# A change to a kernel

A Trainium2 kernel in raw Bass. Each change is traced through the code before it is run; then its result is given, and at the end why.

## The inputs

From the reference program:

~~~python
kernel_name = 'mk_dlrm_tower_d1_rec_r8_974bc6'
~~~

The reference program's inputs, by name, type and shape:

~~~text
dense_ctx: float32 [1024, 16]
ids: int32 [1024, 32]
tbl_0: float32 [125000, 64]
tbl_1: float32 [1000, 64]
tbl_2: float32 [1250, 64]
tbl_3: float32 [1000, 64]
tbl_4: float32 [1250, 64]
tbl_5: float32 [12500, 64]
tbl_6: float32 [1250, 64]
tbl_7: float32 [12500, 64]
tbl_8: float32 [1250, 64]
tbl_9: float32 [1000, 64]
tbl_10: float32 [1000, 64]
tbl_11: float32 [1000, 64]
tbl_12: float32 [1250, 64]
tbl_13: float32 [1250, 64]
tbl_14: float32 [125000, 64]
tbl_15: float32 [125000, 64]
tbl_16: float32 [12500, 64]
tbl_17: float32 [1000, 64]
tbl_18: float32 [12500, 64]
tbl_19: float32 [1000, 64]
tbl_20: float32 [1000, 64]
tbl_21: float32 [1000, 64]
tbl_22: float32 [1000, 64]
tbl_23: float32 [12500, 64]
tbl_24: float32 [12500, 64]
tbl_25: float32 [12500, 64]
tbl_26: float32 [1250, 64]
tbl_27: float32 [1250, 64]
tbl_28: float32 [1000, 64]
tbl_29: float32 [1250, 64]
tbl_30: float32 [1000, 64]
tbl_31: float32 [1250, 64]
W_top1: float32 [544, 512]
b_top1: float32 [512]
W_top2: float32 [512, 256]
b_top2: float32 [256]
W_top3: float32 [256, 1]
L0_rec_kernels: float32 [496, 64, 64]
~~~

## The kernel

This version passes the check below.

~~~python
from contextlib import ExitStack
import concourse.bass as bass
from concourse import mybir
SAMPLES, FEATURES, DIM = 1024, 32, 64
PAIRS = FEATURES * (FEATURES - 1) // 2
DENSE = 16
HIN, H1, H2 = FEATURES + PAIRS + DENSE, 512, 256
ROWS = 128
TILES = SAMPLES // ROWS
GF = 4
GROUPS = FEATURES // GF
GCOLS = GF * DIM
BANK = 512
BANK_PAIRS = BANK // DIM
UNIT_PAIRS = 16
UNIT_COLS = UNIT_PAIRS * DIM
Y_SLOTS = 3
T_SLOTS = 3
XT_SLOTS = 4
BLOCKS = 2
CHUNK_PAIRS = 16
CHUNK_COLS = CHUNK_PAIRS * DIM
CHUNKS = PAIRS // CHUNK_PAIRS
K_SLOTS = 3
K_AHEAD = 8
KB = -(-HIN // 128)
KLAST = HIN - (KB - 1) * 128
ACT_SHARE = 0.38
FOLD_MIN_PAIRS = 12
def first_pair(i):
    return i * (FEATURES - 1) - i * (i - 1) // 2
def plan_units():
    steps = []
    for r in range(GROUPS):
        g = GROUPS - 1 - r
        rows = [i for i in range(GF * g + GF - 1, GF * g - 1, -1) if i < FEATURES - 1]
        units, small = [], []
        def close():
            if small:
                p0 = first_pair(small[-1])
                units.append((p0, sum(FEATURES - 1 - i for i in small),
                              [(i, i + 1, FEATURES - 1 - i, first_pair(i) - p0) for i in reversed(small)]))
                small.clear()
        for i in rows:
            n = FEATURES - 1 - i
            if sum(FEATURES - 1 - k for k in small) + n > UNIT_PAIRS:
                close()
            if n <= UNIT_PAIRS:
                small.append(i)
            else:
                half = (n + 1) // 2
                units.append((first_pair(i), half, [(i, i + 1, half, 0)]))
                units.append((first_pair(i) + half, n - half, [(i, i + 1 + half, n - half, 0)]))
        close()
        steps.append(units)
    return steps
STEPS = plan_units()
UNITS = [(r, unit) for r, step in enumerate(STEPS) for unit in step]
UPT = len(UNITS)
assert UPT % Y_SLOTS == 0 and UPT % T_SLOTS == 0
FIRST_UNIT = [sum(len(s) for s in STEPS[:r]) for r in range(GROUPS)]
ACT_PAIRS = [round(unit[1] * ACT_SHARE) for _, unit in UNITS]
ACT_SUMS = [sum(1 for a in ACT_PAIRS[:u + 1] if a) for u in range(UPT)]
APT = ACT_SUMS[-1]
FOLDED = [u for u in range(UPT) if u % 2 == 0 and UNITS[u][1][1] >= FOLD_MIN_PAIRS]
FPT = len(FOLDED)
TURN_AT = [25 - UPT, 34 - UPT, 38 - UPT, 1, 4, 8, 13, 19]
HIGH_AT = [max(TURN_AT[r] - 6, (TURN_AT + [p - UPT for p in TURN_AT])[r - 2] - 1) for r in range(GROUPS)]
HIGH_AT[0], HIGH_AT[1] = TURN_AT[0] - 6, TURN_AT[1] - 6
LOW_AT = [p + 1 for p in HIGH_AT]
MLP_PLAN = [(("h1", 0), 8, 1), (("h1", 1), 11, 1)]
MLP_PLAN += [(("l1", n), 14 + 9 * n, KB) for n in range(H1 // 128)]
MLP_PLAN += [(("h0", 0), 50, 1), (("h0", 1), 53, 1)]
MLP_PLAN += [(("l2", n), 56 + 8 * n, H1 // 128) for n in range(H2 // 128)] + [(("l3", 0), 72, 1)]
MLP_PARTS = [part for part, _, _ in MLP_PLAN if part[0] != "h0"]
CHUNK_OF = [(PAIRS - 1 - unit[0]) // CHUNK_PAIRS for _, unit in UNITS]
def turns_at(u):
    return [(int(p < 0), r, half) for r, p in enumerate(TURN_AT) for half in range(2) if (p + half) % UPT == u]
def highs_at(u):
    return [(int(p < 0), r) for r, p in enumerate(HIGH_AT) if p % UPT == u]
def tower_kernel(nc, dense_ctx, ids, tables, W1, b1, W2, b2, W3, K, out):
    f32, f32r, i32 = mybir.dt.float32, mybir.dt.float32r, mybir.dt.int32
    ALU = mybir.AluOpType
    ACT = mybir.ActivationFunctionType
    X_AXIS = mybir.AxisListType.X
    ids_v = ids.rearrange("(t p) f -> t p f", p=ROWS)
    dense_v = dense_ctx.rearrange("(t p) c -> t p c", p=ROWS)
    out_v = out.rearrange("(m k p) o -> m p (k o)", k=2, p=ROWS)
    ctx = ExitStack()
    with ctx:
        def sb(name, shape, dt):
            return ctx.enter_context(nc.sbuf_tensor(name, shape, dt))
        def ps(name, cols):
            return ctx.enter_context(nc.psum_tensor(name, [128, cols], f32))
        def sem(name):
            return ctx.enter_context(nc.semaphore(name))
        k_split = sb("k_split", [128, PAIRS * DIM], f32r)
        x = sb("x", [128, 2, FEATURES * DIM], f32)
        x_hi = sb("x_hi", [128, BLOCKS, GF, 2, DIM], f32r)
        x_lo = sb("x_lo", [128, BLOCKS, GF, 2, DIM], f32r)
        xt = sb("xt", [128, XT_SLOTS, GF, 2, ROWS], f32r)
        prod = sb("prod", [128, T_SLOTS, UNIT_COLS], f32)
        h_in = sb("h_in", [128, 2, HIN], f32)
        scratch = sb("scratch", [128, K_SLOTS * CHUNK_COLS], f32)
        hin_t = scratch[:, 0:KB * 256].rearrange("p (k b) -> p k b", k=KB)
        h1_t = scratch[:, KB * 256:KB * 256 + 4 * 256].rearrange("p (k b) -> p k b", k=4)
        h2_t = scratch[:, KB * 256 + 4 * 256:KB * 256 + 6 * 256].rearrange("p (k b) -> p k b", k=2)
        w1 = sb("w1", [128, KB, H1], f32)
        w2 = sb("w2", [128, H1 // 128, H2], f32)
        w3 = sb("w3", [128, H2 // 128], f32)
        bias1 = sb("bias1", [128, H1 // 128], f32)
        bias2 = sb("bias2", [128, H2 // 128], f32)
        ids_sb = sb("ids_sb", [128, 2, FEATURES], i32)
        ident = sb("ident", [128, 128], f32)
        ident_r = sb("ident_r", [128, 128], f32r)
        y_out = sb("y_out", [128, 2], f32)
        y = [ps(f"y{n}", UNIT_COLS) for n in range(Y_SLOTS)]
        x_bank, mlp_bank = ps("x_bank", BANK), ps("mlp_bank", BANK)
        ident_made = sem("ident_made")
        ident_ready = sem("ident_ready")
        k_in = [sem(f"k_in{n}") for n in range(K_SLOTS)]
        k_hi_done = sem("k_hi_done")
        k_ready = sem("k_ready")
        weights_in = sem("weights_in")
        ids_in = [sem(f"ids_in{n}") for n in range(2)]
        gathered = [[sem(f"gathered{k}_{r}") for r in range(GROUPS)] for k in range(2)]
        x_hi_done = sem("x_hi_done")
        x_lo_done = sem("x_lo_done")
        xt_filled = sem("xt_filled")
        xt_ready = sem("xt_ready")
        y_ready = sem("y_ready")
        prod_done = sem("prod_done")
        dve_summed = sem("dve_summed")
        act_summed = sem("act_summed")
        folded = sem("folded")
        z_done = sem("z_done")
        dense_in = [sem(f"dense_in{n}") for n in range(2)]
        h0_filled = sem("h0_filled")
        h0_drained = sem("h0_drained")
        mlp_filled = sem("mlp_filled")
        mlp_drained = sem("mlp_drained")
        out_done = sem("out_done")
        block = ctx.enter_context(nc.Block())
        def wait(eng, semaphore, value):
            if not isinstance(value, int) or value > 0:
                eng.wait_ge(semaphore, value)
        def filled(m, part):
            if part[0] == "h0":
                return h0_filled, 2 * m + part[1] + 1
            return mlp_filled, m * len(MLP_PARTS) + MLP_PARTS.index(part) + 1
        def drained(m, part):
            semaphore, value = filled(m, part)
            return (h0_drained if semaphore is h0_filled else mlp_drained), value
        def turned(m, k):
            return filled(m, (f"h{k}", 1))
        def twice(cols):
            return cols.rearrange("b (f k d) -> b f k d", f=GF, k=1).to_broadcast([128, GF, 2, DIM])
        def pairs_of_tiles(eng, body):
            body(0, True, False)
            with eng.Fori(1, TILES // 2 - 1) as m:
                body(m, False, False)
            body(TILES // 2 - 1, False, True)
        @block.sync
        def _(sp):
            for c in range(CHUNKS):
                if c >= K_SLOTS:
                    sp.wait_ge(k_ready, c - K_SLOTS + 1)
                p0 = PAIRS - (c + 1) * CHUNK_PAIRS
                src = K[p0:p0 + CHUNK_PAIRS].rearrange("p d e -> d p e")
                s = c % K_SLOTS
                dst = scratch[0:DIM, s * CHUNK_COLS:(s + 1) * CHUNK_COLS]
                sp.dma_start(dst.rearrange("d (p e) -> d p e", e=DIM), src).then_inc(k_in[s], 16)
            full = (KB - 1) * 128
            sp.dma_start(w1[:, 0:KB - 1, :], W1[0:full].rearrange("(k p) n -> p k n", p=128)).then_inc(weights_in, 16)
            sp.dma_start(w1[0:KLAST, KB - 1, :], W1[full:HIN]).then_inc(weights_in, 16)
            sp.dma_start(w2[:, :, :], W2.rearrange("(k p) n -> p k n", p=128)).then_inc(weights_in, 16)
            sp.dma_start(w3[:, :], W3.rearrange("(k p) o -> p (k o)", p=128), allow_slow_non_contiguous=True).then_inc(weights_in, 16)
            sp.dma_start(bias1[:, :], b1.rearrange("(k p) -> p k", p=128), allow_slow_non_contiguous=True).then_inc(weights_in, 16)
            sp.dma_start(bias2[:, :], b2.rearrange("(k p) -> p k", p=128), allow_slow_non_contiguous=True).then_inc(weights_in, 16)
            def body(m, first, last):
                for k in range(2):
                    if not first:
                        sp.wait_ge(*turned(m - 1, k))
                    sp.dma_start(h_in[:, k, FEATURES + PAIRS:HIN], dense_v[2 * m + k]).then_inc(dense_in[k], 16)
                if not first:
                    store(m - 1)
            def store(m):
                sp.wait_ge(*drained(m, ("l3", 0)))
                sp.dma_start(out_v[m], y_out[:, :], allow_slow_non_contiguous=True).then_inc(out_done, 16)
            pairs_of_tiles(sp, body)
            store(TILES // 2 - 1)
            sp.wait_ge(out_done, 16 * (TILES // 2))
        @block.gpsimd
        def _(pool):
            nc.gpsimd.memset(ident[:, :], 0.0).then_inc(ident_made, 1)
            pool.wait_ge(ident_made, 1)
            nc.gpsimd.affine_select(out=ident[:, :], in_=ident[:, :], compare_op=ALU.not_equal, fill=1.0,
                                    base=0, pattern=[[-1, 128]], channel_multiplier=1).then_inc(ident_made, 1)
            def load_ids(t, k):
                pool.dma_start(ids_sb[:, k, :], ids_v[t]).then_inc(ids_in[k], 16)
            def gather(k, r, n):
                f = GF * (GROUPS - 1 - r) + n
                nc.gpsimd.indirect_dma_start(
                    x[:, k, f * DIM:(f + 1) * DIM], None, tables[f],
                    bass.IndirectOffsetOnAxis(ap=ids_sb[:, k, f:f + 1], axis=0)).then_inc(gathered[k][r], 16)
            def low_part(m, k, r):
                q = (2 * m + k) * GROUPS + r
                g = GROUPS - 1 - r
                wait(pool, gathered[k][r], (m + 1) * 16 * GF)
                wait(pool, x_hi_done, q + 1)
                wait(pool, xt_filled, 2 * (q + 1 - BLOCKS))
                nc.gpsimd.tensor_tensor(x_lo[:, r % BLOCKS], twice(x[:, k, g * GCOLS:(g + 1) * GCOLS]),
                                        x_hi[:, r % BLOCKS].bitcast(f32), ALU.subtract).then_inc(x_lo_done, 1)
            def x_free(m2, k2):
                wait(pool, ids_in[k2], (m2 + 1) * 16)
                before = 2 * m2 + k2 - 1
                wait(pool, prod_done, before * UPT)
                wait(pool, z_done, before)
                pool.nop(nofuse=True)
            def fold(t, u):
                wait(pool, prod_done, t * UPT + u + 1)
                pairs = prod[:, u % T_SLOTS, 0:(UNITS[u][1][1] - ACT_PAIRS[u]) * DIM].rearrange("b (p e) -> b p e", e=DIM)
                nc.gpsimd.tensor_tensor(pairs[:, :, 0:DIM // 2], pairs[:, :, 0:DIM // 2], pairs[:, :, DIM // 2:DIM],
                                        ALU.add).then_inc(folded, 1)
            def tile(m, k, m2, k2, more, first, last):
                for u in range(UPT):
                    for r in range(GROUPS):
                        if LOW_AT[r] == u and not (first and r < GROUPS - 1):
                            low_part(m, k, r)
                            if r == GROUPS - 1 and more:
                                load_ids(2 * m + k + 2, k)
                        if LOW_AT[r] + UPT == u and not last:
                            low_part(m2, k2, r)
                    if u == 0 and not last:
                        x_free(m2, k2)
                    if not last:
                        for n in range(u * FEATURES // (UPT - 1), min((u + 1) * FEATURES // (UPT - 1), FEATURES)):
                            gather(k2, n // GF, n % GF)
                    if u in FOLDED and not first:
                        fold(2 * m + k, u)
            load_ids(0, 0)
            load_ids(1, 1)
            pool.wait_ge(ids_in[0], 16)
            for r in range(GROUPS):
                for n in range(GF):
                    gather(0, r, n)
                if r:
                    low_part(0, 0, r - 1)
            def body(m, first, last):
                tile(m, 0, m, 1, not last, first, False)
                tile(m, 1, m + 1, 0, not last, False, last)
            pairs_of_tiles(pool, body)
        @block.tensor
        def _(pe):
            def transpose_x(m, k, r, half):
                q = (2 * m + k) * GROUPS + r
                wait(pe, x_lo_done, q + 1)
                wait(pe, xt_ready, 2 * q + half)
                for f in range(2):
                    for n, part in enumerate((x_hi, x_lo)):
                        place = (2 * f + n) * ROWS
                        last = nc.tensor.matmul(x_bank[:, place:place + ROWS],
                                                part[:, r % BLOCKS, 2 * half + f].rearrange("b k d -> b (k d)"),
                                                ident_r[:, :], start=True, stop=True)
                last.then_inc(xt_filled, 1)
            def make_y(m, k, u, first):
                t = 2 * m + k
                r, (p0, pairs, segments) = UNITS[u]
                if u == FIRST_UNIT[r]:
                    wait(pe, xt_ready, 2 * (t * GROUPS + r + 1))
                if first and k == 0:
                    pe.wait_ge(k_ready, CHUNK_OF[u] + 1)
                wait(pe, prod_done, t * UPT + u + 1 - Y_SLOTS)
                dst = y[u % Y_SLOTS]
                for i, _, count, place in segments:
                    cuts = [place] + [c for c in (BANK_PAIRS,) if place < c < place + count] + [place + count]
                    for part in range(2):
                        for a, b in zip(cuts, cuts[1:]):
                            last = nc.tensor.matmul(
                                dst[:, a * DIM:b * DIM], xt[:, r % XT_SLOTS, i % GF, part, :],
                                k_split[:, (p0 + a) * DIM:(p0 + b) * DIM], start=part == 0, stop=part == 1)
                last.then_inc(y_ready, 1)
            def mlp_step(m, part, b, before):
                kind, n = part
                last_one = True
                if b == 0 and before:
                    pe.wait_ge(*drained(*before))
                if kind in ("h0", "h1"):
                    k = int(kind[1])
                    if n == 0:
                        t = 2 * m + k
                        wait(pe, dve_summed, (t + 1) * UPT)
                        wait(pe, act_summed, (t + 1) * APT)
                        wait(pe, z_done, t + 1)
                        wait(pe, dense_in[k], (m + 1) * 16)
                    for j in range(KB - 1) if n == 0 else [KB - 1]:
                        cols = slice(j * 128, min((j + 1) * 128, HIN))
                        place = j % (KB - 1) * ROWS
                        done = nc.tensor.transpose(mlp_bank[0:cols.stop - cols.start, place:place + ROWS],
                                                   h_in[:, k, cols], ident[:, :])
                elif kind == "l1":
                    if n == 0 and b == 0:
                        pe.wait_ge(*drained(m, ("h1", 1)))
                    rows = 128 if b < KB - 1 else KLAST
                    last_one = b == KB - 1
                    done = nc.tensor.matmul(mlp_bank[:, 0:256], w1[0:rows, b, n * 128:(n + 1) * 128],
                                            hin_t[0:rows, b, :], start=b == 0, stop=last_one)
                elif kind == "l2":
                    if n == 0 and b == 0:
                        pe.wait_ge(*drained(m, ("l1", H1 // 128 - 1)))
                    last_one = b == H1 // 128 - 1
                    done = nc.tensor.matmul(mlp_bank[:, 0:256], w2[:, b, n * 128:(n + 1) * 128],
                                            h1_t[:, b, :], start=b == 0, stop=last_one)
                else:
                    pe.wait_ge(*drained(m, ("l2", H2 // 128 - 1)))
                    for k in range(2):
                        for j in range(H2 // 128):
                            done = nc.tensor.matmul(mlp_bank[:, k:k + 1], h2_t[:, j, k * ROWS:(k + 1) * ROWS],
                                                    w3[:, j:j + 1], start=j == 0, stop=j == H2 // 128 - 1)
                if last_one:
                    done.then_inc(filled(m, part)[0], 1)
            def body(m, first, last):
                before = None if first else (m - 1, ("h0", 1))
                for k in range(2):
                    for u in range(UPT):
                        for ahead, r, half in turns_at(u):
                            if not (last and k and ahead):
                                transpose_x(m + (k + ahead) // 2, (k + ahead) % 2, r, half)
                        for part, at, steps in MLP_PLAN:
                            own = part[0] == "h0"
                            b = k * UPT + u - at
                            if 0 <= b < steps and (own or not first):
                                mlp_step(m if own else m - 1, part, b, before)
                                if b == steps - 1:
                                    before = (m if own else m - 1, part)
                        make_y(m, k, u, first)
            pe.wait_ge(ident_ready, 1)
            for r in range(3):
                for half in range(2):
                    transpose_x(0, 0, r, half)
            pe.wait_ge(ident_made, 2)
            body(0, True, False)
            pe.wait_ge(weights_in, 6 * 16)
            with pe.Fori(1, TILES // 2 - 1) as m:
                body(m, False, False)
            m = TILES // 2 - 1
            body(m, False, True)
            before = (m - 1, ("l3", 0))
            for part, _, steps in MLP_PLAN:
                if part[0] != "h0":
                    for b in range(steps):
                        mlp_step(m, part, b, before)
                    before = (m, part)
        @block.vector
        def _(dve):
            dve.wait_ge(ident_made, 2)
            nc.vector.tensor_copy(ident_r[:, :], ident[:, :]).then_inc(ident_ready, 1)
            split = [0]
            def split_k(upto):
                while split[0] <= min(upto, CHUNKS - 1):
                    c = split[0]
                    split[0] += 1
                    p0 = PAIRS - (c + 1) * CHUNK_PAIRS
                    cols = slice(p0 * DIM, p0 * DIM + CHUNK_COLS)
                    s = c % K_SLOTS
                    dve.wait_ge(k_hi_done, c + 1)
                    nc.vector.tensor_tensor(k_split[DIM:128, cols], scratch[0:DIM, s * CHUNK_COLS:(s + 1) * CHUNK_COLS],
                                            k_split[0:DIM, cols].bitcast(f32), ALU.subtract).then_inc(k_ready, 1)
            def sum_unit(t, k, u, first):
                p0, pairs, _ = UNITS[u][1]
                mine = pairs - ACT_PAIRS[u]
                dve.wait_ge(prod_done, t * UPT + u + 1)
                width = DIM
                if is_folded(u, first and k == 0):
                    width = DIM // 2
                    dve.wait_ge(folded, (t - 1) * FPT + FOLDED.index(u) + 1)
                nc.vector.tensor_reduce(
                    h_in[:, k, FEATURES + p0:FEATURES + p0 + mine],
                    prod[:, u % T_SLOTS, 0:mine * DIM].rearrange("b (p e) -> b p e", e=DIM)[:, :, 0:width],
                    X_AXIS, ALU.add).then_inc(dve_summed, 1)
            def is_folded(u, first_tile):
                return u in FOLDED and not first_tile
            def body(m, first, last):
                for k in range(2):
                    t = 2 * m + k
                    if not first:
                        dve.wait_ge(*turned(m - 1, k))
                    for u, (r, (p0, pairs, segments)) in enumerate(UNITS):
                        if first and k == 0:
                            split_k(CHUNK_OF[min(u + K_AHEAD, UPT - 1)])
                        if u == FIRST_UNIT[r]:
                            dve.wait_ge(gathered[k][r], (m + 1) * 16 * GF)
                        dve.wait_ge(y_ready, t * UPT + u + 1)
                        before = u - T_SLOTS
                        wait(dve, act_summed, t * APT + ACT_SUMS[before] if before >= 0
                             else (t - 1) * APT + ACT_SUMS[before + UPT])
                        wait(dve, dve_summed, t * UPT + before + 1)
                        for n, (i, j, count, place) in enumerate(segments):
                            cols = slice(place * DIM, (place + count) * DIM)
                            done = nc.vector.tensor_tensor(prod[:, u % T_SLOTS, cols], y[u % Y_SLOTS][:, cols],
                                                           x[:, k, j * DIM:(j + count) * DIM], ALU.mult)
                        done.then_inc(prod_done, 1)
                        if u > 1 and is_folded(u - 2, first and k == 0):
                            sum_unit(t, k, u - 2, first)
                        if u and not is_folded(u - 1, first and k == 0):
                            sum_unit(t, k, u - 1, first)
                    nc.vector.tensor_reduce(h_in[:, k, 0:FEATURES], x[:, k, :].rearrange("b (f e) -> b f e", e=DIM),
                                            X_AXIS, ALU.add).then_inc(z_done, 1)
                    if is_folded(UPT - 2, first and k == 0):
                        sum_unit(t, k, UPT - 2, first)
                    sum_unit(t, k, UPT - 1, first)
            pairs_of_tiles(dve, body)
        @block.scalar
        def _(act):
            split = [0]
            def split_k(upto):
                while split[0] <= min(upto, CHUNKS - 1):
                    c = split[0]
                    split[0] += 1
                    p0 = PAIRS - (c + 1) * CHUNK_PAIRS
                    s = c % K_SLOTS
                    act.wait_ge(k_in[s], (c // K_SLOTS + 1) * 16)
                    nc.scalar.activation(k_split[0:DIM, p0 * DIM:p0 * DIM + CHUNK_COLS],
                                         scratch[0:DIM, s * CHUNK_COLS:(s + 1) * CHUNK_COLS], ACT.Copy)\
                        .then_inc(k_hi_done, 1)
            def high_part(m, k, r):
                q = (2 * m + k) * GROUPS + r
                g = GROUPS - 1 - r
                wait(act, gathered[k][r], (m + 1) * 16 * GF)
                wait(act, xt_filled, 2 * (q + 1 - BLOCKS))
                wait(act, x_lo_done, q + 1 - BLOCKS)
                nc.scalar.activation(x_hi[:, r % BLOCKS], twice(x[:, k, g * GCOLS:(g + 1) * GCOLS]), ACT.Copy)\
                    .then_inc(x_hi_done, 1)
            def keep_x(m, k, r, half):
                wait(act, xt_filled, 2 * ((2 * m + k) * GROUPS + r) + half + 1)
                nc.scalar.activation(xt[:, r % XT_SLOTS, 2 * half:2 * half + 2].rearrange("p f n b -> p (f n b)"),
                                     x_bank[:, :], ACT.Copy).then_inc(xt_ready, 1)
            def sum_unit(m, k, u, first):
                if first and k == 0:
                    split_k(CHUNK_OF[min(u + 2 + K_AHEAD, UPT - 1)])
                if not ACT_PAIRS[u]:
                    return
                p0, pairs, _ = UNITS[u][1]
                act.wait_ge(prod_done, (2 * m + k) * UPT + u + 1)
                for p in range(pairs - ACT_PAIRS[u], pairs):
                    cols = prod[:, u % T_SLOTS, p * DIM:(p + 1) * DIM]
                    done = nc.scalar.activation(cols, cols, ACT.Copy,
                                                accum_out=h_in[:, k, FEATURES + p0 + p:FEATURES + p0 + p + 1])
                done.then_inc(act_summed, 1)
            def mlp_out(m, part):
                kind, n = part
                act.wait_ge(*filled(m, part))
                if kind in ("h0", "h1"):
                    cols = slice(int(kind[1]) * ROWS, int(kind[1]) * ROWS + ROWS)
                    if n == 0:
                        done = nc.scalar.activation(hin_t[:, 0:KB - 1, cols],
                                                    mlp_bank[:, :].rearrange("p (b c) -> p b c", b=KB - 1), ACT.Copy)
                    else:
                        done = nc.scalar.activation(hin_t[0:KLAST, KB - 1, cols], mlp_bank[0:KLAST, 0:ROWS], ACT.Copy)
                elif kind == "l1":
                    done = nc.scalar.activation(h1_t[:, n, :], mlp_bank[:, 0:256], ACT.Relu, bias=bias1[:, n:n + 1])
                elif kind == "l2":
                    done = nc.scalar.activation(h2_t[:, n, :], mlp_bank[:, 0:256], ACT.Relu, bias=bias2[:, n:n + 1])
                else:
                    wait(act, out_done, m * 16)
                    done = nc.scalar.activation(y_out[:, :], mlp_bank[:, 0:2], ACT.Copy)
                done.then_inc(drained(m, part)[0], 1)
            def body(m, first, last):
                for k in range(2):
                    for u in range(UPT):
                        for ahead, r in highs_at(u):
                            if not (last and k and ahead):
                                high_part(m + (k + ahead) // 2, (k + ahead) % 2, r)
                        for ahead, r, half in turns_at((u + 1) % UPT):
                            if u + 1 < UPT and not (last and k and ahead):
                                keep_x(m + (k + ahead) // 2, (k + ahead) % 2, r, half)
                        for part, at, steps in MLP_PLAN:
                            own = part[0] == "h0"
                            if at + steps == k * UPT + u and (own or not first):
                                mlp_out(m if own else m - 1, part)
                        if u == 0 and not first:
                            act.wait_ge(*turned(m - 1, k))
                        sum_unit(m, k, u, first)
            split_k(2)
            high_part(0, 0, 0)
            split_k(4)
            high_part(0, 0, 1)
            keep_x(0, 0, 0, 0)
            keep_x(0, 0, 0, 1)
            split_k(6)
            high_part(0, 0, 2)
            keep_x(0, 0, 1, 0)
            keep_x(0, 0, 1, 1)
            high_part(0, 0, 3)
            keep_x(0, 0, 2, 0)
            keep_x(0, 0, 2, 1)
            high_part(0, 0, 4)
            body(0, True, False)
            act.wait_ge(weights_in, 6 * 16)
            with act.Fori(1, TILES // 2 - 1) as m:
                body(m, False, False)
            m = TILES // 2 - 1
            body(m, False, True)
            for part in MLP_PARTS:
                mlp_out(m, part)
_INS = ["dense_ctx", "ids"] + [f"tbl_{f}" for f in range(32)] + ["W_top1", "b_top1", "W_top2", "b_top2", "W_top3",
                                                                "L0_rec_kernels"]
_OUT = ((1024, 1), "float32")
def kernel(**inputs):
    import numpy as _np
    import concourse.bacc as _bacc
    from concourse import mybir as _mybir
    from concourse.bass_utils import run_bass_kernel_spmd as _run
    nc = _bacc.Bacc("TRN2", target_bir_lowering=False, num_devices=1)
    arrays, args = {}, {}
    for name in _INS:
        a = _np.ascontiguousarray(inputs[name])
        arrays[f"in_{name}_dram"] = a
        args[name] = nc.dram_tensor(f"in_{name}_dram", a.shape, _mybir.dt.from_np(a.dtype), kind="ExternalInput").ap()
    out = nc.dram_tensor("out_0_dram", _OUT[0], _mybir.dt.from_np(_np.dtype(_OUT[1])), kind="ExternalOutput").ap()
    tower_kernel(nc, args["dense_ctx"], args["ids"], [args[f"tbl_{f}"] for f in range(32)], args["W_top1"],
                 args["b_top1"], args["W_top2"], args["b_top2"], args["W_top3"], args["L0_rec_kernels"], out)
    r = _run(nc, [arrays], core_ids=[0])
    return r.results[0]["out_0_dram"]
~~~

## The check

Each version is built for the chip and then run in the instruction-level simulator with its race detector on. The run must end, and the outputs must be finite and agree with the reference within bounds. A version can fail by a data race, a semaphore race, a deadlock, NaN or inf, wrong values, a read of memory that it has not written, or a refusal by the build. The simulator fills memory that was never written with NaN and refuses most reads of bytes that still belong to an earlier tile.

## Change 1, to the kernel above

~~~diff
--- before.py
+++ after.py
@@ -64,18 +64,17 @@
 APT = ACT_SUMS[-1]
 FOLDED = [u for u in range(UPT) if u % 2 == 0 and UNITS[u][1][1] >= FOLD_MIN_PAIRS]
 FPT = len(FOLDED)
-TURN_AT = [25 - UPT, 34 - UPT, 38 - UPT, 1, 4, 8, 13, 19]
-HIGH_AT = [max(TURN_AT[r] - 6, (TURN_AT + [p - UPT for p in TURN_AT])[r - 2] - 1) for r in range(GROUPS)]
-HIGH_AT[0], HIGH_AT[1] = TURN_AT[0] - 6, TURN_AT[1] - 6
+TURN_AT = [(-18, -15), (-12, -9), (-7, -4), (0, 2), (5, 7), (10, 12), (15, 17), (19, 21)]
+HIGH_AT = [max(TURN_AT[r][0] - 6, TURN_AT[r - 2][1] - 1 - (UPT if r < 2 else 0)) for r in range(GROUPS)]
 LOW_AT = [p + 1 for p in HIGH_AT]
-MLP_PLAN = [(("h1", 0), 8, 1), (("h1", 1), 11, 1)]
-MLP_PLAN += [(("l1", n), 14 + 9 * n, KB) for n in range(H1 // 128)]
-MLP_PLAN += [(("h0", 0), 50, 1), (("h0", 1), 53, 1)]
-MLP_PLAN += [(("l2", n), 56 + 8 * n, H1 // 128) for n in range(H2 // 128)] + [(("l3", 0), 72, 1)]
-MLP_PARTS = [part for part, _, _ in MLP_PLAN if part[0] != "h0"]
+MLP_PLAN = [(("h1", 0), [4]), (("h1", 1), [8])]
+MLP_PLAN += [(("l1", n), [12 + 10 * n + b for b in (0, 1, 3, 4, 6)]) for n in range(H1 // 128)]
+MLP_PLAN += [(("h0", 0), [52]), (("h0", 1), [56])]
+MLP_PLAN += [(("l2", n), [60 + 8 * n + b for b in (0, 1, 3, 4)]) for n in range(H2 // 128)] + [(("l3", 0), [76])]
+MLP_PARTS = [part for part, _ in MLP_PLAN if part[0] != "h0"]
 CHUNK_OF = [(PAIRS - 1 - unit[0]) // CHUNK_PAIRS for _, unit in UNITS]
 def turns_at(u):
-    return [(int(p < 0), r, half) for r, p in enumerate(TURN_AT) for half in range(2) if (p + half) % UPT == u]
+    return [(int(p < 0), r, half) for r, turns in enumerate(TURN_AT) for half, p in enumerate(turns) if p % UPT == u]
 def highs_at(u):
     return [(int(p < 0), r) for r, p in enumerate(HIGH_AT) if p % UPT == u]
 def tower_kernel(nc, dense_ctx, ids, tables, W1, b1, W2, b2, W3, K, out):
@@ -326,12 +325,11 @@
                         for ahead, r, half in turns_at(u):
                             if not (last and k and ahead):
                                 transpose_x(m + (k + ahead) // 2, (k + ahead) % 2, r, half)
-                        for part, at, steps in MLP_PLAN:
+                        for part, units in MLP_PLAN:
                             own = part[0] == "h0"
-                            b = k * UPT + u - at
-                            if 0 <= b < steps and (own or not first):
-                                mlp_step(m if own else m - 1, part, b, before)
-                                if b == steps - 1:
+                            if k * UPT + u in units and (own or not first):
+                                mlp_step(m if own else m - 1, part, units.index(k * UPT + u), before)
+                                if k * UPT + u == units[-1]:
                                     before = (m if own else m - 1, part)
                         make_y(m, k, u, first)
             pe.wait_ge(ident_ready, 1)
@@ -346,9 +344,9 @@
             m = TILES // 2 - 1
             body(m, False, True)
             before = (m - 1, ("l3", 0))
-            for part, _, steps in MLP_PLAN:
+            for part, units in MLP_PLAN:
                 if part[0] != "h0":
-                    for b in range(steps):
+                    for b in range(len(units)):
                         mlp_step(m, part, b, before)
                     before = (m, part)
         @block.vector
@@ -474,9 +472,9 @@
                         for ahead, r, half in turns_at((u + 1) % UPT):
                             if u + 1 < UPT and not (last and k and ahead):
                                 keep_x(m + (k + ahead) // 2, (k + ahead) % 2, r, half)
-                        for part, at, steps in MLP_PLAN:
+                        for part, units in MLP_PLAN:
                             own = part[0] == "h0"
-                            if at + steps == k * UPT + u and (own or not first):
+                            if units[-1] == k * UPT + u and (own or not first):
                                 mlp_out(m if own else m - 1, part)
                         if u == 0 and not first:
                             act.wait_ge(*turned(m - 1, k))
~~~

### Trace

1. The diff, in order.
   - `TURN_AT` becomes a pair of units per group, one for each half. `HIGH_AT` is recomputed from it, and `LOW_AT` follows. These touch x_hi, x_lo, x_bank, xt and the semaphores xt_filled, xt_ready, x_hi_done, x_lo_done.
   - `MLP_PLAN` becomes explicit unit lists. This touches mlp_bank, hin_t, h1_t, h2_t, mlp_filled, mlp_drained, h0_filled and h0_drained.
   - `MLP_PARTS` unpacks two fields.
   - `turns_at` enumerates the pairs.
   - The PE body picks the step index with `units.index(...)`.
   - The PE tail loops over `len(units)`.
   - The ACT body calls `mlp_out` at `units[-1]`, one unit earlier relative to the PE than before.

2. Unit counts. Row i has 31-i pairs.
   - Group r=0 has rows 30, 29, 28, which make one unit of 6.
   - r=1 has 4+5+6=15 and 7, so two units.
   - r=2 (8, 9, 10, 11) has four, and r=3 (12..15) has four.
   - r=4 (16, 17, 18, 19) has 1+2+2+2 = 7.
   - r=5, 6, 7 have eight each.
   - UPT = 1+2+4+4+7+24 = 42, and FIRST_UNIT = [0, 1, 3, 7, 11, 18, 26, 34].

3. The new `HIGH_AT`.
   - r=0: max(-24, 17-1-42=-26) = -24. r=1: max(-18, 21-1-42=-22) = -18.
   - r=2: max(-13, -16) = -13. r=3: max(-6, -10) = -6. r=4: max(-1, -5) = -1.
   - r=5: 4. r=6: 9. r=7: 13.
   - `LOW_AT` = [-23, -17, -12, -5, 0, 5, 10, 14].

   Does the hand-written prologue still match? ACT's prologue issues `high_part` for r=0..4, and exactly those five `HIGH_AT` values are negative. PE's prologue transposes r=0..2, and exactly those three groups have negative turns. The prologue matches.

4. Pool. `LOW_AT[4]` moves from -1 to 0. Is it lost or doubled? In the first tile `not (first and r < GROUPS - 1)` skips it, and the prologue has already issued `low_part(0, 0, r - 1)` for r-1 = 0..6. In later tiles u=0 issues it for the current tile, and `LOW_AT[r] + UPT == u` would need u=42, which never occurs. Each low part is therefore issued once. `load_ids` stays after r=7, at u=14. This place closes.

5. `turns_at` on the PE. p=0 gives `(0, 3, 0)` at u=0, and p=2 gives `(0, 3, 1)` at u=2. Negative turns land at 24, 27, 30, 33, 35, 38 with ahead=1. Every half of every group occurs once per tile, so the PE issues the full sequence. The order by q and half stays ascending: r=3 at 0 and 2, r=4 at 5 and 7, up to r=7 at 19 and 21, then the next tile's r=0 at 24.

6. ACT's partner of that schedule is `for ahead, r, half in turns_at((u + 1) % UPT): if u + 1 < UPT and not (...): keep_x(...)`. Which p values can it see? u runs 0..41. For u=0..40 the argument is 1..41. For u=41 the argument is 0, but the guard `u + 1 < UPT` is 42 < 42, which is false. A turn at unit 0 is therefore never kept.

   Did the earlier plan have one? Its turns modulo 42 were 25, 26, 34, 35, 38, 39, 1, 2, 4, 5, 8, 9, 13, 14, 19 and 20, with none at 0. The new plan has exactly one turn at 0: r=3, half 0.

7. Is that half kept anywhere else? The prologue calls `keep_x` for r=0, 1, 2 only, both halves, which makes six increments of xt_ready. No other line calls `keep_x`. So `keep_x(0, 0, 3, 0)` is absent on ACT.

8. The first tile by hand (m=0, k=0).
   - PE prologue: xt_filled reaches 6, with ACT's six copies bringing xt_ready to 6. ACT's `high_part(0, 0, 3)` waits xt_filled 2*(4-2)=4 and `high_part(0, 0, 4)` waits 6. Both are met.
   - PE u=0: `transpose_x(0, 0, 3, 0)` has q=3. It waits x_lo_done 4 and xt_ready 6, and its last matmul takes xt_filled to 7. Then `make_y` for u=0 waits xt_ready 2 and proceeds.
   - PE u=1: no turn. `make_y` waits xt_ready 4, which is met.
   - PE u=2: `transpose_x(0, 0, 3, 1)` executes `wait(pe, xt_ready, 2 * q + half)`, that is 7.
   - ACT u=0: `turns_at(1)` is empty, and `sum_unit` waits prod_done 1, which PE and DVE can supply.
   - ACT u=1: `turns_at(2)` yields r=3, half 1. `keep_x` waits xt_filled 2*3+1+1 = 8.
   - xt_ready stands at 6 and PE needs 7. xt_filled stands at 7 and ACT needs 8.

   Only ACT increments xt_ready and only PE increments xt_filled. Each engine sits at its wait with its remaining instructions behind it, so the cycle is closed.

9. Could something else fail sooner? By u=2 of the first tile the MLP has not run: h1, l1, l2 and l3 need `not first`, and the own h0 parts begin at unit 52. The x_bank write at u=0 waits xt_ready 6, so the previous copy out of x_bank has finished. The x_hi and x_lo slots are guarded by the xt_filled waits of `high_part` and `low_part`, which are unchanged. The y slots are unreused for u=0..2. No unordered access appears before the stop.

10. The MLP plan, briefly. The l1 lists have five entries; KB = ceil(544/128) = 5, which agrees. The l2 lists have four, matching H1/128 = 4. The units run 4, 8, 12..48, 52, 56, 60..72, 76, all under 84 and in part order, and each list is increasing, so `units.index` gives b correctly. `mlp_out` at `units[-1]` still waits `filled`. At such a unit ACT may first wait in `keep_x` for a transpose at u+1. The PE reaches that transpose without needing this drain, because the bank's drain wait comes only with the next part, at least two units later. This hunk closes.

11. Weighing. The hunks for Pool, the prologue and the MLP hold. The turn at unit 0 has no copy out of x_bank, because of the guard in ACT's loop. The result does not depend on timing: PE stops at xt_ready 7 and ACT at xt_filled 8 in the first tile on every schedule, with DVE and Pool then starving behind them. The forecast is a hang.

Verdict before the run: it deadlocks (chance of passing: 2 in 100).

### Result

The version deadlocked.

~~~text
DeadlockException: Deadlock detected!
simulate(): machine quiescent with 33 timeline(s) still parked — deadlock:
  core 0 I-1309: parked on SemWait { wait: SyncWait { sync_type: semaphore, id: 129, ant_name: Some("xt_ready"), wait_mode: sem_ge_imm, wait_value: Some(7), wait_reg: None }, receive_overhead_ns: 29 }
  core 0 I-283: parked on SemWait { wait: SyncWait { sync_type: semaphore, id: 126, ant_name: Some("x_hi_done"), wait_mode: sem_ge_imm, wait_value: Some(6), wait_reg: None }, receive_overhead_ns: 8 }
  core 0 I-3726: parked on SemWait { wait: SyncWait { sync_type: semaphore, id: 130, ant_name: Some("y_ready"), wait_mode: sem_ge_imm, wait_value: Some(3), wait_reg: None }, receive_overhead_ns: 7 }
[cut]
~~~

## Trying a fix

Steps 6 to 8 found it: PE's xt_ready 7 is `2 * q + half` for q=3, half 1; x_hi_done 6 and y_ready 3 are Pool and DVE starving. ACT's line is cut. Moving r=3 to units 1 and 3 restores its copy.

~~~diff
--- before.py
+++ after.py
@@ -65,5 +65,5 @@
 FOLDED = [u for u in range(UPT) if u % 2 == 0 and UNITS[u][1][1] >= FOLD_MIN_PAIRS]
 FPT = len(FOLDED)
-TURN_AT = [(-18, -15), (-12, -9), (-7, -4), (0, 2), (5, 7), (10, 12), (15, 17), (19, 21)]
+TURN_AT = [(-18, -15), (-12, -9), (-7, -4), (1, 3), (5, 7), (10, 12), (15, 17), (19, 21)]
 HIGH_AT = [max(TURN_AT[r][0] - 6, TURN_AT[r - 2][1] - 1 - (UPT if r < 2 else 0)) for r in range(GROUPS)]
 LOW_AT = [p + 1 for p in HIGH_AT]
~~~

ACT now meets both halves of r=3, at u=0 and u=2, and no turn falls on unit 0. `HIGH_AT[3]` becomes -5 and `LOW_AT[3]` -4, still negative as the prologue needs; the other entries stay. Group 3 is first used at unit 7 and group 4 turns at 5, so slots and order hold. A fault in the new MLP plan, which the stop hid, is the remaining risk, and a small one. Chance of passing: 91 in 100.

The patched version passed the check.

The run confirms that this stop is gone and that the two halves of r=3, at units 1 and 3, are both copied; the patched version was not run on a chip. The patch cures the fault, adds no wait, and gives up only the units 0 and 2 that the change had chosen for the turns of r=3, which now come one unit later. ACT's guard `u + 1 < UPT` would still drop such a turn from a later `TURN_AT`. The MLP hunk ran only with the rest, so it is not proven alone.

## Why change 1 failed

The rule comes from the code: a `wait_ge` whose increment lies behind its own waiter never ends. ACT looks one unit ahead and cannot see unit 0, so a turn there is filled by PE and kept by nobody. Before the change the table had no turn at that unit, and that alone protected these lines. A chip would hang too (not run); the Trainium skill's hang guide lists unsatisfiable semaphore waits as a cause.

The trace in hindsight. The forecast of a hang was right. Step 6 decided it by finding that `u + 1 < UPT` drops the turn at unit 0, and step 8 gave the values that close the cycle.

Recounted, and they hold: UPT 42, the `HIGH_AT` and `LOW_AT` lists of step 3, the five prologue high parts, the six prologue copies, and the MLP units up to 76 of step 10.

The patched version keeps the MLP schedule of step 10 and the Pool schedule of step 4, except that r=3's high and low parts move one unit later. Together they pass in the simulator; on a chip they are not run.

To carry over. When a schedule table feeds both a producer loop and a consumer loop that looks one unit ahead, enumerate on each side which entries it visits, unit 0 and the last unit included, and check that every fill has its copy out.
